# A change to a kernel

A Trainium2 kernel in raw Bass. Each change is traced through the code before it is run; then its result is given, and at the end why.

## The inputs

The reference program's inputs, by name, type and shape:

~~~text
x: float32 [16, 512, 128]
adj: float32 [512, 512]
L0_gnn_alpha_train: float32 [512]
L0_gnn_w: float32 [128, 128]
L0_gnn_d: float32 [128]
L0_gnn_fc_in_w: float32 [128, 128]
L0_gnn_fc_in_b: float32 [128]
L1_gnn_W1: float32 [128, 128]
L1_gnn_b1: float32 [128]
L1_gnn_W2: float32 [128, 128]
L1_gnn_b2: float32 [128]
~~~

## The kernel

This version passes the check below. Parts that the changes do not touch are left out, as marked.

~~~python
import math
import numpy as np
import concourse.bass as bass
from concourse import mybir
from contextlib import ExitStack
F32 = mybir.dt.float32
ALU = mybir.AluOpType
ACT = mybir.ActivationFunctionType
AX = mybir.AxisListType
P = 128
N = 512
T = N // P
D = 128
B = 16
C = B * D
STEPS = 8
BINOMIAL = [[math.comb(n, i) for i in range(STEPS + 1)] for n in range(STEPS + 1)]
DT = 1.0 / STEPS
LEAF = 16
LEVELS = [32, 64, 128, 256, 512]
EPS = 2.0 ** -24
LN_EPS = 1e-5
TINY = 1e-34
BIG = 1024.0
CHUNKS = 24
SWEEPS = 4
SMALLEST_SQUARE = 1e-36
STEEPEST = 1e18
CHAIN = 8
PANEL = 16
SPARK = 1e-16
STEP3 = 3
EULER_GROUPS = 127
NEWTON = 9
INV = 7
# ... lines 36 to 58 left out
    def __init__(self, eng, sem):
        self.eng, self.sem, self.n = eng, sem, 0
    def __call__(self, ins):
        self.post(ins)
        self.sync()
    def post(self, ins):
        ins.then_inc(self.sem, 1)
        self.n += 1
    def sync(self):
        self.eng.wait_ge(self.sem, self.n)
    def mark(self, ins):
        self.post(ins)
        return self.n
    def wait(self, number):
        self.eng.wait_ge(self.sem, number)
    def restart(self):
        self.sync()
        self.eng.sem_clear(self.sem)
        self.n = 0
def take(eng, sem):
    eng.wait_ge(sem, 1)
    eng.sem_clear(sem)
def wide(ap, n):
    return ap.unsqueeze(2).broadcast_to([ap.shape[0], ap.shape[1], n])
def eig_gnn(nc, x, adj, alpha, w, d, fcw, fcb, W1, b1, W2, b2, consts, out, stop=99):
    ctx = ExitStack()
    with ctx:
        def sb(name, shape):
            return ctx.enter_context(nc.sbuf_tensor(name, shape, F32))
        def sem(name):
            return ctx.enter_context(nc.semaphore(name))
        ps = [ctx.enter_context(nc.psum_tensor(f"ps{i}", [P, N], F32)) for i in range(8)]
        ident = sb("ident", [P, P + 1])
        iota = sb("iota", [P, N])
        G = sb("G", [P, STEPS, P])
# ... lines 94 to 98 left out
        lower = sb("lower", [P, P])
        before = sb("before", [P, T, N])
# ... lines 101 to 118 left out
        sparks = sb("sparks", [P, P, 2])
        swap = sb("swap", [2 * PANEL, 2 * PANEL])
        A = sb("A", [P, T, N])
        AsT = sb("AsT", [P, T, N])
        UR = sb("UR", [P, 2 * T * N])
        U = UR[:, 0:T * N].rearrange("p (t n) -> p t n", t=T)
        m3 = UR[:, T * N:2 * T * N].rearrange("p (t n) -> p t n", t=T)
        pairs = UR[:, :].rearrange("p (t n s) -> p t n s", t=T, s=2)
        flat = UR[:, :].rearrange("p (t m) -> p t m", t=T)
# ... lines 128 to 130 left out
        erow = sb("erow", [P, N + 2])
        am = sb("am", [P, N + 8])
        qrow = sb("qrow", [P, N])
        small = sb("small", [P, 64])
        NL = N // LEAF
# ... lines 136 to 172 left out
        x_ready = sem("x_ready")
        row_ready = sem("row_ready")
        root_ready = sem("root_ready")
        xm_ready = sem("xm_ready")
        r_ready = sem("r_ready")
        rq_ready = sem("rq_ready")
        yq_ready = sem("yq_ready")
        zq_ready = sem("zq_ready")
        unit_cleared = sem("unit_cleared")
        signs_ready = sem("signs_ready")
# ... lines 183 to 185 left out
        beta_ready = sem("beta_ready")
        u1_ready = sem("u1_ready")
        u_ready = sem("u_ready")
        y_done = sem("y_done")
        y0_ready = sem("y0_ready")
# ... lines 191 to 291 left out
        split = ctx.enter_context(nc.sbuf_tensor("split", [P, 4, 2 * T], BF16))
# ... lines 293 to 300 left out
        NPART = 3
# ... lines 302 to 309 left out
        def windows(b):
            wl = max(b, P)
            return [(w, wl, range(w // P, (w + wl) // P)) for w in range(0, N, wl)]
        def window(b, j):
            wl = max(b, P)
            w0 = j * P // wl * wl
            return slice(w0, w0 + wl)
        def while_leaves_left(eng, more, ready, sweep, after=None):
            left = eng.alloc_register("leaves_left")
            eng.wait_ge(ready, 1)
            eng.sem_clear(ready)
            with eng.Fori(0, CHUNKS):
                eng.reg_load(left, more[0:1, 0:1].bitcast(mybir.dt.int32))
                with eng.If_ne(left, 0):
                    with eng.Fori(0, SWEEPS):
                        sweep()
                    if after:
                        after()
                    take(eng, ready)
        NOTE = small[:, 23:24]
        S0, RN, Q, RQ, HK, RB, SG, GT, GZ, INVB, NINVB, U1, TMP, P0, BETAQ, RB0, HAL = (small[:, i:i + 1] for i in range(17))
        NA, CY = small[:, 44:49], small[:, 50:52]
        XN, N2, AL = (NA[:, i:i + 1] for i in (2, 3, 4))
        corr, y, z, ucN, tcol, y0, acorr, yq = (c4[:, i, :] for i in range(8))
        MB, SPART, MBS = small[:, 32:33], small[:, 33:34], small[:, 34:36]
# ... lines 335 to 337 left out
        def tiles_on(k):
            return slice((k + 1) // P, T)
        def window_of(k):
            tp = (k + 1) // P
            return tp, T - tp, (k + 1) % P
        def panels():
            for kb in range(PANEL, N - 1, PANEL):
                tp, n_on, pp = window_of(kb)
                if kb + 3 + n_on < N - 1:
                    yield kb, tp, n_on
        first_pair, current = [0] * N, [0] * N
        for i, (kb, tp, n_on) in enumerate(panels()):
# ... lines 350 to 352 left out
        def panel_stage(k):
            kb = k - k % PANEL
            if kb in panel_at and k - kb < 3 + panel_at[kb][2]:
                return (kb, k - kb) + panel_at[kb]
            return None
        def column_of(k, tiles, s):
            return pairs[:, tiles, k, s]
        def euler_units(k):
            return (0, 0) if k < 8 or k >= 3 * P - 1 else (0, 3) if k < 10 else (1, 1) if window_of(k)[1] > 2 else (0, 2)
        Mrow, AH = before, notafter
        Mt, M2t, M3t = AsT, m1, m2
        powers = [ident[:, 0:P]] + [h[:, (i // 4), 3 * N + (i % 4) * P:3 * N + (i % 4 + 1) * P] for i in range(STEPS)]
# ... lines 365 to 373 left out
        def place_leaf(eng, b):
            p0 = (b % per) * LEAF
            eng.dma_start(Vt[p0:p0 + LEAF, b // per, b * LEAF:(b + 1) * LEAF], Zq[b:b + 1, :, :]).then_inc(leaves_placed, 16)
# ... lines 377 to 422 left out
        def _(pe):
# ... lines 424 to 436 left out
            def spread(bank, column, t=0):
                for j in range(t, T):
                    last = nc.tensor.transpose(bank[:, j * P:(j + 1) * P], column[:, j:j + 1].broadcast_to([P, P]),
                                               ident[:, 0:P])
                return last
# ... lines 442 to 569 left out
            def reflected_product(k):
                tp, n_on, pp = window_of(k)
                if n_on >= 2:
                    pe.wait_ge(z_ready, k + 1)
                    nc.tensor.matmul(ps[1][:, 0:1], ones[:, :], SPART, start=True, stop=True).then_inc(s_ready, 1)
                else:
                    pe.wait_ge(zq_ready, k + 1)
                    pe.wait_ge(u_ready, k + 1)
                    nc.tensor.matmul(ps[1][:, 0:1], pairs[:, tp, k, 1:2].broadcast_to([P, P]), pairs[:, tp, k, 0:1],
                                     start=True, stop=True).then_inc(s_ready, 1)
            state = euler()
            adds_done = 0
            narrow_from = next(k for k in range(N) if window_of(k)[1] == 1)
            for k in range(N - 1):
# ... lines 584 to 589 left out
                def pivot_row():
                    if npend:
                        pe.wait_ge(r_ready, k)
                        nc.tensor.matmul(ps[4][:, 0:2 * npend], over(one), flat[:, tp, 2 * first:2 * k],
                                         start=True, stop=True).then_inc(pivot_row_ready, 1)
                if n_on == 1:
                    reflected_product(k - 1)
                pe.wait_ge(x_ready, k + 1)
                if n_on > 1:
# ... lines 599 to 602 left out
                    next(state, None)
                if k <= narrow_from:
                    pe.wait_ge(xm_ready, k + 1)
                if k:
                    pe.wait_ge(u_ready, k)
                    pe.wait_ge(zq_ready, k)
                for j in range(tp, T):
                    last = nc.tensor.matmul(ps[2][:, 0:2 * npend + 3], over(x_of(j)), flat[:, j, 2 * first:2 * k + 3],
                                            start=(j == tp), stop=(j == T - 1))
# ... lines 612 to 614 left out
                if n_on == 1:
                    if not final:
                        if current[k] != current[k - 1]:
                            pe.wait_ge(panel_added, adds_done)
                        nc.tensor.matmul(ps[3][:, 0:1], mats[current[k]][:, tp, tp * P:(tp + 1) * P], x_of(tp),
                                         start=True, stop=True).then_inc(y0_ready, 1)
                    pivot_row()
                for _ in range(euler_units(k)[1]):
                    next(state, None)
                stage = panel_stage(k)
# ... lines 625 to 655 left out
                    pe.wait_ge(y_done, k + 1)
                    nc.tensor.matmul(ps[3][:, 8:10], over(y[:, 0:1]), flat[:, tp, 2 * k + 1:2 * k + 3],
                                     start=True, stop=True).then_inc(cy_ready, 1)
            for _ in state:
                pass
            pe.wait_ge(diagonal_ready, 1)
            nc.tensor.matmul(ps[0][:, 0:1], ident[:, 0:1].broadcast_to([P, P]), small[:, 40:41], start=True, stop=True)
# ... lines 663 to 668 left out
            def count_left():
                take(pe, left_ready)
                nc.tensor.matmul(ps[0][0:1, 0:1], qs[:, 8:9], ones[0:NL, 0:1], start=True, stop=True).then_inc(left_summed, 1)
# ... lines 672 to 815 left out
        def _(pool):
# ... lines 817 to 833 left out
            def preparations():
                pool.wait_ge(weights_loaded, 16 * 8)
                ts(dcol[:, :], dcol[:, :], 0.0, 1.0, ALU.max, ALU.min).then_inc(constants_ready, 1)
                pool.wait_ge(gate_ready, 1)
                yield
                for j in range(T):
                    mine = slice(j * P, (j + 1) * P)
                    z.post(ts(Mrow[:, j, :], m1[:, j, :], c4[:, 14, j:j + 1], None, ALU.mult))
                    z(ts(offset_field[:, j, :], ident[:, 0:P], c4[:, 15, j:j + 1], None, ALU.mult))
                    last = tt(Mrow[:, j, mine], Mrow[:, j, mine], offset_field[:, j, :], ALU.add)
                    if j == T - 1:
                        last.then_inc(scaled_adj_ready, 1)
                    yield
                for _ in range(12):
                    yield
                pool.wait_ge(euler_stored, 16)
                tt(offset_cols, offset_cols, binomials, ALU.mult).then_inc(offsets_scaled, 1)
                for j in range(STEPS - 1, -1, -1):
                    for i in range(STEPS - j):
                        z(ts(cI[:, :], powers[i], DT * BINOMIAL[i + j][j], None, ALU.mult))
                        z(tt(terms[j], terms[j], cI[:, :], ALU.add))
                        yield
                nc.gpsimd.tensor_copy(small[:, 41:42], ones[:, 0:1]).then_inc(terms_ready, 1)
                yield
            setup = preparations()
            for k in range(N - 1):
                pool.wait_ge(root_ready, 2 * k + 2)
                z(ts(SG, AL, 0.0, 0.5, ALU.is_ge, ALU.subtract))
                tt(HAL, AL, SG, ALU.mult).then_inc(signs_ready, 1)
                z(ts(GZ, XN, 0.0, 0.5, ALU.is_le, ALU.subtract))
                tt(P0, GZ, SG, ALU.mult).then_inc(signs_ready, 1)
                ts(GT, XN, 0.0, None, ALU.is_gt).then_inc(signs_ready, 1)
                if window_of(k)[1] > 1:
                    pool.wait_ge(signs_ready, 3 * k + 3)
                    pool.wait_ge(beta_ready, k + 1)
                    z(tt(U1, AL, erow[:, k:k + 1], ALU.subtract))
                    tt(U1, U1, GT, ALU.mult).then_inc(u1_ready, 1)
                if k >= 4:
                    next(setup, None)
                if k % PANEL == PANEL - 1:
                    z.restart()
            z.restart()
# ... lines 876 to 884 left out
            def products():
                z.post(tt(zcos[:, :, :], Zr[:, :, :], over_rows(cos_r), ALU.mult))
                z(nc.gpsimd.tensor_copy(znsin[:, :, :], over_rows(nsin_r)))
                tt(zsin[:, :, :], Zr[:, :, :], over_rows(nsin_r), ALU.mult).then_inc(products_ready, 1)
            def finish_rotations():
                take(pool, carry_ready)
                z(tt(Zr[:, :, 1:LEAF], carry[:, :, 1:LEAF], over_rows(cos_r)[:, :, 0:LEAF - 1], ALU.mult))
                z.post(tt(Zr[:, :, 1:LEAF], Zr[:, :, 1:LEAF], zsin[:, :, 0:LEAF - 1], ALU.subtract))
                z(nc.gpsimd.tensor_copy(Zr[:, :, 0:1], carry[:, :, 0:1]))
                z.restart()
            def sweep():
                finish_rotations()
                nc.gpsimd.tensor_copy(rots[0:1, 2, LEAF - 1:LEAF], rots[0:1, 0, LEAF - 1:LEAF]).then_inc(rotations_applied, 1)
                take(pool, rotations_ready)
                products()
# ... lines 900 to 905 left out
        def _(act):
            def layernorm_scalar(done):
                for j in range(T):
                    act.wait_ge(centred_ready, done + j + 1)
                    nc.scalar.activation(m1w[:, :], hT[:, j * C:(j + 1) * C] if done else h[:, j, :],
                                         ACT.Square).then_inc(squares_ready, 1)
                    act.wait_ge(variances_ready, done + j + 1)
                    nc.scalar.activation(lnv[:, 1, :], lnv[:, 0, :], ACT.Sqrt).then_inc(deviations_ready, 1)
# ... lines 914 to 999 left out
            for k in range(N - 1):
# ... lines 1001 to 1005 left out
                    act.wait_ge(x_ready, k + 1)
                    nc.scalar.activation(column_of(k, slice(tp + 1, T), 0), column_of(k, slice(tp + 1, T), 1), ACT.Copy)
                    nc.scalar.activation(pairs[:, tp, k, 0:1], pairs[:, tp, k, 1:2], ACT.Copy, scale=below).then_inc(xm_ready, 1)
                act.wait_ge(dots_ready, k + 1)
                nc.scalar.activation(S0, ps[2][:, 2 * npend + 1:2 * npend + 2], ACT.Sqrt).then_inc(root_ready, 1)
                if npend:
                    nc.scalar.activation(NA, ps[2][:, 2 * npend - 2:2 * npend + 3], ACT.Copy).then_inc(root_ready, 1)
# ... lines 1013 to 1017 left out
                    nc.scalar.activation(pairs[:, tp - 1, k, 0:1], ident[:, 0:1], ACT.Copy, scale=0.0)
                if not final:
                    after = (k + 2) % P
                    if n_on > 1:
                        act.wait_ge(invb_ready, k + 1)
                        nc.scalar.activation(MB, below, ACT.Copy, scale=INVB).then_inc(mb_ready, 1)
                        act.wait_ge(y_done, k + 1)
# ... lines 1025 to 1034 left out
                        act.wait_ge(rq_ready, k + 1)
                        nc.scalar.activation(yq[:, 0:n_on], y[:, 0:n_on], ACT.Copy, scale=RQ).then_inc(yq_ready, 1)
                    act.wait_ge(u1_ready, k + 1)
                    nc.scalar.activation(pairs[:, tp, k, 0:1], ident[:, pp:pp + 1], ACT.Identity, scale=U1,
                                         bias=pairs[:, tp, k, 0:1]).then_inc(u_ready, 1)
                for _ in range(sum(euler_units(k))):
                    next(state, None)
                stage = panel_stage(k)
                if stage:
# ... lines 1044 to 1055 left out
            def sweep():
                take(act, shift_square_ready)
                nc.scalar.activation(qs[:, 1:2], qs[:, 0:1], ACT.Sqrt).then_inc(shift_root_ready, 1)
                take(act, pair_square_ready)
                nc.scalar.activation(qs[:, 3:4], qs[:, 2:3], ACT.Sqrt).then_inc(pair_root_ready, 1)
                take(act, sweep_squares_ready)
                nc.scalar.activation(roots[:, 1, :, :], roots[:, 0, :, :], ACT.Sqrt).then_inc(sweep_roots_ready, 1)
# ... lines 1063 to 1111 left out
        def _(dve):
# ... lines 1113 to 1159 left out
            h_.post(nc.vector.tensor_copy(column_of(0, slice(1, T), 1), A[:, 1:T, 0]))
            stt(out=pairs[:, 0, 0, 1:2], in0=A[:, 0, 0:1], scalar=lower[:, 0:1], in1=sparks[:, 1, 1:2],
                op0=ALU.mult, op1=ALU.add).then_inc(x_ready, 1)
            def corrections(out, tiles, n_on, first, npend, bank, space):
                swapped = bank[:, 0:2 * npend].rearrange("p (l s) -> p l s", s=2)[:, :, ::-1]
                if n_on == 1:
                    return h_.mark(stt(out=space[:, 0:2 * npend].rearrange("p (l s) -> p l s", s=2),
                                       in0=pairs[:, T - 1, first:first + npend, :], scalar=1.0, in1=swapped,
                                       op0=ALU.mult, op1=ALU.mult, accum_out=out[:, 0:1]))
                mine = space[:, 0:n_on * 2 * npend]
                h_(tt(mine.rearrange("p (t l s) -> p t l s", t=n_on, s=2), pairs[:, tiles, first:first + npend, :],
                      swapped.unsqueeze(1).broadcast_to([P, n_on, npend, 2]), ALU.mult))
                return h_.mark(nc.vector.tensor_reduce(out[:, 0:n_on], mine.rearrange("p (t l) -> p t l", t=n_on), AX.X, ALU.add))
            def next_reflected(k):
                tp, n_on, pp = window_of(k)
                on, here = slice(tp, T), slice(0, n_on)
                first, npend = first_pair[k], k - first_pair[k]
                mat = mats[current[k]]
                a1 = AH[:, on, k]
                if npend:
                    dve.wait_ge(pivot_row_ready, k)
                    h_.wait(corrections(acorr, on, n_on, first, npend, ps[4], am[:, 192:384]))
                    h_(tt(a1, mat[:, on, k + 1], acorr[:, here], ALU.add))
                else:
                    h_(nc.vector.tensor_copy(a1, mat[:, on, k + 1]))
                if k == N - 2:
                    return
                if n_on == 1:
                    h_.post(stt(out=z[:, here], in0=a1, scalar=erow[:, k:k + 1], in1=y[:, here], op0=ALU.mult, op1=ALU.subtract))
                else:
                    dve.wait_ge(yq_ready, k + 1)
                    stt(out=column_of(k, on, 1), in0=a1, scalar=BETAQ, in1=yq[:, here],
                        op0=ALU.mult, op1=ALU.subtract).then_inc(zq_ready, 1)
                    dve.wait_ge(zq_ready, k + 1)
                    dve.wait_ge(u_ready, k + 1)
                    stt(out=am[:, 508:508 + n_on], in0=column_of(k, on, 1), scalar=1.0, in1=column_of(k, on, 0),
                        op0=ALU.mult, op1=ALU.mult, accum_out=SPART).then_inc(z_ready, 1)
            narrow_from = next(k for k in range(N) if window_of(k)[1] == 1)
            state = {"panel": 0, "added": 0}
            def householder(k):
# ... lines 1200 to 1205 left out
                x_now, u_now = column_of(k, on, 1), column_of(k, on, 0)
                beta = erow[:, k:k + 1]
                below = lower[:, pp:pp + 1]
                dve.wait_ge(x_ready, k + 1)
                if k == narrow_from:
                    tt(u_now, x_now, below, ALU.mult).then_inc(xm_ready, 1)
                if k and window_of(k - 1)[1] > 1:
                    next_reflected(k - 1)
                stage = panel_stage(k)
                if stage:
# ... lines 1216 to 1228 left out
                    for i in range(n_on):
                        h_.post(stt(out=scratch[i][:, w], in0=mat[:, tp + i, w], scalar=1.0, in1=ps[0][:, w],
                                    op0=ALU.mult, op1=ALU.mult, accum_out=y0[:, i:i + 1]))
                if k:
                    dve.wait_ge(s_ready, k)
                    has_hk = h_.mark(ts(HK, ps[1][:, 0:1], RQ, -0.5, ALU.mult, ALU.mult))
                dve.wait_ge(root_ready, 2 * k + 1)
                inverse = h_.mark(nc.vector.reciprocal(RB0, S0))
                dve.wait_ge(root_ready, 2 * k + 2)
                if k:
                    tb, nb, _ = window_of(k - 1)
                    h_.wait(has_hk)
                    has_fix = h_.mark(stt(out=ps[2][:, 2 * npend - 1:2 * npend], in0=NA[:, 0:1], scalar=HK, in1=NA[:, 1:2],
                                          op0=ALU.mult, op1=ALU.add))
                    if nb == 1:
                        dve.wait_ge(u_ready, k)
                    stt(out=column_of(k - 1, slice(tb, T), 1), in0=column_of(k - 1, slice(tb, T), 0), scalar=HK,
                        in1=column_of(k - 1, slice(tb, T), 1), op0=ALU.mult, op1=ALU.add).then_inc(r_ready, 1)
                h_.wait(inverse)
                has_rn = h_.mark(stt(out=RN, in0=N2, scalar=RB0, in1=S0, op0=ALU.mult, op1=ALU.add))
                if npend and not final:
                    dve.wait_ge(r_ready, k)
                    h_.wait(has_fix)
                    has_corr = corrections(corr, on, n_on, first, npend, ps[2], am[:, 0:192])
                h_.wait(has_rn)
                has_rb = h_.mark(nc.vector.reciprocal(RB, RN))
                dve.wait_ge(signs_ready, 3 * k + 1)
                has_q = h_.mark(stt(out=Q, in0=RN, scalar=HAL, in1=N2, op0=ALU.mult, op1=ALU.add))
                if wide_now:
                    dve.wait_ge(signs_ready, 3 * k + 2)
                    h_.wait(has_rb)
                    stt(out=INVB, in0=P0, scalar=8.0, in1=RB, op0=ALU.mult, op1=ALU.mult).then_inc(invb_ready, 1)
                if not final:
                    if not wide_now:
                        dve.wait_ge(y0_ready, k + 1 - narrow_from)
                    source = y0[:, here] if wide_now else ps[3][:, here]
                    if npend:
                        h_.wait(has_corr)
                        tt(y[:, here], source, corr[:, here], ALU.add).then_inc(y_done, 1)
                    else:
                        h_.sync()
                        nc.vector.tensor_copy(y[:, here], source).then_inc(y_done, 1)
                if wide_now:
                    dve.wait_ge(y_done, k + 1)
                    h_.post(tt(CY[:, 1:2], y[:, 0:1], ident[:, pp:pp + 1], ALU.mult))
                    stt(out=am[:, 504:504 + n_on], in0=y[:, here], scalar=1.0, in1=x_now,
                        op0=ALU.mult, op1=ALU.mult, accum_out=CY[:, 0:1]).then_inc(y_ready, 1)
                    h_.wait(has_q)
                    nc.vector.reciprocal(RQ, Q).then_inc(rq_ready, 1)
                    h_.post(stt(out=NINVB, in0=P0, scalar=-8.0, in1=RB, op0=ALU.mult, op1=ALU.mult))
                    dve.wait_ge(xm_ready, k + 1)
                    dve.wait_ge(rq_ready, k + 1)
                    h_.post(ts(ucN[:, here], u_now, RQ, None, ALU.mult))
                    ts(beta, RN, P0, 2.0, ALU.mult, ALU.mult).then_inc(beta_ready, 1)
                    dve.wait_ge(beta_ready, k + 1)
                    h_.post(tt(BETAQ, beta, RQ, ALU.mult))
                else:
                    h_.wait(has_q)
                    has_rq = h_.mark(nc.vector.reciprocal(RQ, Q))
                    dve.wait_ge(signs_ready, 3 * k + 2)
                    h_.wait(has_rb)
                    has_invb = h_.mark(stt(out=NINVB, in0=P0, scalar=-8.0, in1=RB, op0=ALU.mult, op1=ALU.mult))
                    has_beta = h_.mark(ts(beta, RN, P0, 2.0, ALU.mult, ALU.mult))
                    if not final:
                        masks = lower[:, pp:pp + 2][:, ::-1]
                        h_.wait(has_rq)
                        h_.post(stt(out=ucN[:, 0:2], in0=x_now[:, 0:1].broadcast_to([P, 2]), scalar=RQ, in1=masks,
                                    op0=ALU.mult, op1=ALU.mult))
                        h_.wait(has_invb)
                        has_mb = h_.mark(ts(MBS, masks, NINVB, None, ALU.mult))
                        h_.wait(has_beta)
                        dve.wait_ge(signs_ready, 3 * k + 3)
                        stt(out=U1, in0=AL, scalar=beta, in1=GT, op0=ALU.subtract, op1=ALU.mult).then_inc(u1_ready, 1)
                        dve.wait_ge(y_done, k + 1)
                        h_.wait(has_mb)
                        h_.post(stt(out=tcol[:, 0:2], in0=MBS, scalar=y[:, 0:1], in1=sparks[:, (k + 2) % P, :],
                                    op0=ALU.mult, op1=ALU.subtract))
                    next_reflected(k)
                if final:
                    return
                dve.wait_ge(cy_ready, k + 1)
                h_.sync()
                has_tmp = h_.mark(stt(out=TMP, in0=NINVB, scalar=ps[3][:, 8:9], in1=ps[3][:, 9:10], op0=ALU.mult, op1=ALU.add))
                if not wide_now:
                    ts(x_now, z[:, here], RQ, None, ALU.mult).then_inc(zq_ready, 1)
                    h_.wait(has_tmp)
                    stt(out=pairs[:, tp, k + 1, :], in0=ucN[:, 0:2], scalar=TMP, in1=tcol[:, 0:2],
                        op0=ALU.mult, op1=ALU.subtract).then_inc(x_ready, 1)
                    return
                dve.wait_ge(t_ready, k + 1)
                h_.wait(has_tmp)
                on_next = tiles_on(k + 1)
                off = on_next.start - tp
                stt(out=column_of(k + 1, on_next, 1), in0=ucN[:, off:n_on], scalar=TMP, in1=tcol[:, off:n_on],
# ... lines 1323 to 1331 left out
                householder(k)
                if k % PANEL == PANEL - 1:
                    h_.restart()
            h_.post(nc.vector.memset(erow[:, N - 1:N + 2], 0.0))
            for j in range(T):
                first = max(j * P, 1)
                at, diagonal = slice(first - 1, (j + 1) * P - 1), junk[:, first:(j + 1) * P]
# ... lines 1339 to 1369 left out
            def magnitude(out, x):
                return nc.vector.scalar_tensor_tensor(out=out, in0=x, scalar=-1.0, in1=x, op0=ALU.mult, op1=ALU.max)
            U32 = mybir.dt.uint32
            R = NL
# ... lines 1374 to 1393 left out
            LEFT, REV, FWD, RF = S1(8), S1(9), S1(10), S1(11)
# ... lines 1395 to 1397 left out
            D_, E_ = Dq[:, 0:LEAF], Eq[:, 0:LEAF]
# ... lines 1399 to 1409 left out
            W_ = lambda i: qw[:, i, :]
# ... lines 1411 to 1413 left out
            V_ = lambda i: qv[:, i, 1:LEAF + 1]
            NEXT = lambda i: qv[:, i, 2:LEAF + 2]
            PREV = lambda i: qv[:, i, 0:LEAF]
# ... lines 1417 to 1420 left out
            XR, ROOTS, HALVES = roots[:, 0, :, :], roots[:, 1, :, :], roots[:, 2, :, :]
# ... lines 1422 to 1438 left out
            def picked(acc, arr, onehot, scratch):
                q.post(stt(out=scratch, in0=arr, scalar=1.0, in1=onehot, op0=ALU.mult, op1=ALU.mult, accum_out=acc))
            DL, _, EL, DL1, DIF, E4, _, SG1, SG2, DEN, TWO, NTWO, MR = (S1(i) for i in range(12, 25))
            NSIG = S1(25)
# ... lines 1443 to 1520 left out
            def pivots():
                for n, i in enumerate(range(LEAF - 2, -1, -1)):
                    inverse = q.mark(nc.vector.reciprocal(at(TV, i + 1), at(QV if n else AV, i + 1)))
                    two_by_two(2 * n)
                    q.wait(inverse)
                    pivot = q.mark(stt(out=at(QV, i), in0=at(TV, i + 1), scalar=at(NB, i), in1=at(AV, i),
                                       op0=ALU.mult, op1=ALU.add))
                    two_by_two(2 * n + 1)
                    q.wait(pivot)
# ... lines 1530 to 1625 left out
            def count_left():
                nc.vector.tensor_copy(S1(62), S1(61)).then_inc(left_ready, 1)
                take(dve, left_summed)
                nc.vector.tensor_copy(more_a[:, :], ps[0][0:1, 0:1]).then_inc(more_a_ready, 1)
                nc.vector.tensor_copy(more_g[:, :], ps[0][0:1, 0:1]).then_inc(more_g_ready, 1)
                nc.vector.tensor_copy(more_p[:, :], ps[0][0:1, 0:1]).then_inc(more_p_ready, 1)
                nc.vector.tensor_copy(more_d[:, :], ps[0][0:1, 0:1]).then_inc(more_d_ready, 1)
# ... lines 1633 to 1639 left out
            L = lambda i: lanes[:, i, :]
# ... lines 1641 to 1644 left out
            def own_value(dst, src):
                for j in range(T):
                    g.post(stt(out=junk[:, j * P:(j + 1) * P], in0=src[:, j * P:(j + 1) * P], scalar=1.0,
                               in1=ident[:, 0:P], op0=ALU.mult, op1=ALU.mult, accum_out=dst[:, j:j + 1]))
                g.sync()
            sg, ae2, u = qrow, am[:, 0:N], U_row
            ORG = small[:, 20:21]
            OWN, LOWOWN, OWNPEN = own_m[:, 0, :], own_m[:, 1, :], own_m[:, 2, :]
# ... lines 1653 to 1665 left out
            CHANGED = small[:, 28:29]
# ... lines 1667 to 1748 left out
                def close_pairs(which):
                    g.post(tt(t1, ds, before_of(12), ALU.subtract))
                    g(tt(t2, z2, before_of(4), ALU.add))
                    g.post(tt(t1, t1, t1, ALU.mult))
                    g(tt(t2, t2, t2, ALU.mult))
                    g.post(tt(t1, t1, z2, ALU.mult))
                    g(tt(each(t2), each(t2), wide(tol2, b), ALU.mult))
                    g(tt(t1, t1, before_of(4), ALU.mult))
                    g(tt(t1, t1, t2, ALU.is_le))
                    g(tt(which, t1, pv, ALU.mult))
                def rotate_pairs():
                    g.post(nc.vector.tensor_tensor_scan(zz, fl, z2, 0.0, ALU.mult, ALU.add))
                    g(nc.vector.tensor_tensor_scan(w, fl, zd, 0.0, ALU.mult, ALU.add))
                    g(nc.vector.reciprocal(rz, zz))
                    g(tt(t1, w, rz, ALU.mult))
                    g(tt(t1, t1, ds, ALU.subtract))
                    g(tt(t1, t1, fl, ALU.mult))
                    g(tt(dp, t1, ds, ALU.add))
                    close_pairs(newfl)
                    g(tt(t1, newfl, fl, ALU.not_equal))
                    g(nc.vector.tensor_reduce(CHANGED, t1, AX.X, ALU.max))
# ... lines 1770 to 1855 left out
                def shifted(origin):
                    g(stt(out=far, in0=nact, scalar=-BIG / 3, in1=origin, op0=ALU.mult, op1=ALU.add))
                    for j in range(T):
                        win = window(b, j)
                        g.post(stt(out=Dm[:, j, :], in0=dall[:, win], scalar=far[:, j:j + 1], in1=pen[:, win],
                                   op0=ALU.subtract, op1=ALU.add))
                    g.sync()
# ... lines 1863 to 1898 left out
                def distances():
                    g.post(tt(a_, t4, gR, ALU.add))
                    g(tt(bb, t4, nlast, ALU.mult))
                    g.post(tt(bb, gL, bb, ALU.subtract))
                    g(tt(x2, a_, nlast, ALU.mult))
                    g.post(tt(H, a_, bb, ALU.mult))
                    g(tt(x2, bb, x2, ALU.subtract))
                    g(tt(rhoH, H, rho4, ALU.mult))
# ... lines 1907 to 2011 left out
_INS = ["x", "adj", "L0_gnn_alpha_train", "L0_gnn_w", "L0_gnn_d", "L0_gnn_fc_in_w", "L0_gnn_fc_in_b",
        "L1_gnn_W1", "L1_gnn_b1", "L1_gnn_W2", "L1_gnn_b2"]
STOP = 99
def kernel(**inputs):
# ... lines 2016 to 2019 left out
    for name in _INS:
        a = np.ascontiguousarray(inputs[name])
        arrays[f"in_{name}"] = a
        args.append(nc.dram_tensor(f"in_{name}", a.shape, mybir.dt.from_np(a.dtype), kind="ExternalInput").ap())
    for name, table in shape_constants().items():
        a = np.ascontiguousarray(table, dtype=np.float32)
        arrays[name] = a
        consts[name] = nc.dram_tensor(name, a.shape, F32, kind="ExternalInput").ap()
    out = nc.dram_tensor("out_0", (B, N, D), F32, kind="ExternalOutput").ap()
# ... lines 2029 to 2032 left out
~~~

## The check

Each version is built for the chip and then run in the instruction-level simulator with its race detector on. The run must end, and the outputs must be finite and agree with the reference within bounds. A version can fail by a data race, a semaphore race, a deadlock, NaN or inf, wrong values, a read of memory that it has not written, or a refusal by the build. The simulator fills memory that was never written with NaN and refuses most reads of bytes that still belong to an earlier tile.

## Change 1, to the kernel above

~~~diff
--- before.py
+++ after.py
@@ -176,6 +176,8 @@
         xm_ready = sem("xm_ready")
         r_ready = sem("r_ready")
         rq_ready = sem("rq_ready")
+        ucn_ready = sem("ucn_ready")
+        bq_ready = sem("bq_ready")
         yq_ready = sem("yq_ready")
         zq_ready = sem("zq_ready")
         unit_cleared = sem("unit_cleared")
@@ -358,7 +360,7 @@
         def column_of(k, tiles, s):
             return pairs[:, tiles, k, s]
         def euler_units(k):
-            return (0, 0) if k < 8 or k >= 3 * P - 1 else (0, 3) if k < 10 else (1, 1) if window_of(k)[1] > 2 else (0, 2)
+            return (0, 1, 0) if 8 <= k < 3 * P - 1 else (0, 0, 0)
         Mrow, AH = before, notafter
         Mt, M2t, M3t = AsT, m1, m2
         powers = [ident[:, 0:P]] + [h[:, (i // 4), 3 * N + (i % 4) * P:3 * N + (i % 4 + 1) * P] for i in range(STEPS)]
@@ -574,8 +576,7 @@
                     nc.tensor.matmul(ps[1][:, 0:1], ones[:, :], SPART, start=True, stop=True).then_inc(s_ready, 1)
                 else:
                     pe.wait_ge(zq_ready, k + 1)
-                    pe.wait_ge(u_ready, k + 1)
-                    nc.tensor.matmul(ps[1][:, 0:1], pairs[:, tp, k, 1:2].broadcast_to([P, P]), pairs[:, tp, k, 0:1],
+                    nc.tensor.matmul(ps[1][:, 0:2], z[:, 0:1].broadcast_to([P, P]), flat[:, tp, 2 * k:2 * k + 4:3],
                                      start=True, stop=True).then_inc(s_ready, 1)
             state = euler()
             adds_done = 0
@@ -592,7 +593,7 @@
                         pe.wait_ge(r_ready, k)
                         nc.tensor.matmul(ps[4][:, 0:2 * npend], over(one), flat[:, tp, 2 * first:2 * k],
                                          start=True, stop=True).then_inc(pivot_row_ready, 1)
-                if n_on == 1:
+                if k == narrow_from:
                     reflected_product(k - 1)
                 pe.wait_ge(x_ready, k + 1)
                 if n_on > 1:
@@ -603,9 +604,10 @@
                     next(state, None)
                 if k <= narrow_from:
                     pe.wait_ge(xm_ready, k + 1)
+                    if k:
+                        pe.wait_ge(zq_ready, k)
                 if k:
                     pe.wait_ge(u_ready, k)
-                    pe.wait_ge(zq_ready, k)
                 for j in range(tp, T):
                     last = nc.tensor.matmul(ps[2][:, 0:2 * npend + 3], over(x_of(j)), flat[:, j, 2 * first:2 * k + 3],
                                             start=(j == tp), stop=(j == T - 1))
@@ -618,6 +620,8 @@
                             pe.wait_ge(panel_added, adds_done)
                         nc.tensor.matmul(ps[3][:, 0:1], mats[current[k]][:, tp, tp * P:(tp + 1) * P], x_of(tp),
                                          start=True, stop=True).then_inc(y0_ready, 1)
+                    if k > narrow_from:
+                        reflected_product(k - 1)
                     pivot_row()
                 for _ in range(euler_units(k)[1]):
                     next(state, None)
@@ -656,6 +660,8 @@
                     pe.wait_ge(y_done, k + 1)
                     nc.tensor.matmul(ps[3][:, 8:10], over(y[:, 0:1]), flat[:, tp, 2 * k + 1:2 * k + 3],
                                      start=True, stop=True).then_inc(cy_ready, 1)
+                for _ in range(euler_units(k)[2]):
+                    next(state, None)
             for _ in state:
                 pass
             pe.wait_ge(diagonal_ready, 1)
@@ -844,7 +850,7 @@
                     if j == T - 1:
                         last.then_inc(scaled_adj_ready, 1)
                     yield
-                for _ in range(12):
+                for _ in range(17):
                     yield
                 pool.wait_ge(euler_stored, 16)
                 tt(offset_cols, offset_cols, binomials, ALU.mult).then_inc(offsets_scaled, 1)
@@ -863,12 +869,15 @@
                 z(ts(GZ, XN, 0.0, 0.5, ALU.is_le, ALU.subtract))
                 tt(P0, GZ, SG, ALU.mult).then_inc(signs_ready, 1)
                 ts(GT, XN, 0.0, None, ALU.is_gt).then_inc(signs_ready, 1)
-                if window_of(k)[1] > 1:
+                if k < N - 2:
+                    pool.wait_ge(beta_ready, k + 1)
                     pool.wait_ge(signs_ready, 3 * k + 3)
-                    pool.wait_ge(beta_ready, k + 1)
                     z(tt(U1, AL, erow[:, k:k + 1], ALU.subtract))
                     tt(U1, U1, GT, ALU.mult).then_inc(u1_ready, 1)
+                    pool.wait_ge(rq_ready, k + 1)
+                    tt(BETAQ, erow[:, k:k + 1], RQ, ALU.mult).then_inc(bq_ready, 1)
                 if k >= 4:
+                    next(setup, None)
                     next(setup, None)
                 if k % PANEL == PANEL - 1:
                     z.restart()
@@ -1006,6 +1015,8 @@
                     act.wait_ge(x_ready, k + 1)
                     nc.scalar.activation(column_of(k, slice(tp + 1, T), 0), column_of(k, slice(tp + 1, T), 1), ACT.Copy)
                     nc.scalar.activation(pairs[:, tp, k, 0:1], pairs[:, tp, k, 1:2], ACT.Copy, scale=below).then_inc(xm_ready, 1)
+                for _ in range(euler_units(k - 1)[2] if k else 0):
+                    next(state, None)
                 act.wait_ge(dots_ready, k + 1)
                 nc.scalar.activation(S0, ps[2][:, 2 * npend + 1:2 * npend + 2], ACT.Sqrt).then_inc(root_ready, 1)
                 if npend:
@@ -1018,6 +1029,10 @@
                     nc.scalar.activation(pairs[:, tp - 1, k, 0:1], ident[:, 0:1], ACT.Copy, scale=0.0)
                 if not final:
                     after = (k + 2) % P
+                    if n_on == 1:
+                        act.wait_ge(rq_ready, k + 1)
+                        act.wait_ge(y_done, k + 1)
+                        nc.scalar.activation(yq[:, 0:1], y[:, 0:1], ACT.Copy, scale=RQ).then_inc(yq_ready, 1)
                     if n_on > 1:
                         act.wait_ge(invb_ready, k + 1)
                         nc.scalar.activation(MB, below, ACT.Copy, scale=INVB).then_inc(mb_ready, 1)
@@ -1037,7 +1052,7 @@
                     act.wait_ge(u1_ready, k + 1)
                     nc.scalar.activation(pairs[:, tp, k, 0:1], ident[:, pp:pp + 1], ACT.Identity, scale=U1,
                                          bias=pairs[:, tp, k, 0:1]).then_inc(u_ready, 1)
-                for _ in range(sum(euler_units(k))):
+                for _ in range(sum(euler_units(k)[0:2])):
                     next(state, None)
                 stage = panel_stage(k)
                 if stage:
@@ -1160,15 +1175,20 @@
             h_.post(nc.vector.tensor_copy(column_of(0, slice(1, T), 1), A[:, 1:T, 0]))
             stt(out=pairs[:, 0, 0, 1:2], in0=A[:, 0, 0:1], scalar=lower[:, 0:1], in1=sparks[:, 1, 1:2],
                 op0=ALU.mult, op1=ALU.add).then_inc(x_ready, 1)
-            def corrections(out, tiles, n_on, first, npend, bank, space):
+            def sums(out, tiles, n_on, first, npend, bank, space):
                 swapped = bank[:, 0:2 * npend].rearrange("p (l s) -> p l s", s=2)[:, :, ::-1]
                 if n_on == 1:
                     return h_.mark(stt(out=space[:, 0:2 * npend].rearrange("p (l s) -> p l s", s=2),
                                        in0=pairs[:, T - 1, first:first + npend, :], scalar=1.0, in1=swapped,
-                                       op0=ALU.mult, op1=ALU.mult, accum_out=out[:, 0:1]))
+                                       op0=ALU.mult, op1=ALU.mult, accum_out=out[:, 0:1])), None
                 mine = space[:, 0:n_on * 2 * npend]
-                h_(tt(mine.rearrange("p (t l s) -> p t l s", t=n_on, s=2), pairs[:, tiles, first:first + npend, :],
-                      swapped.unsqueeze(1).broadcast_to([P, n_on, npend, 2]), ALU.mult))
+                return h_.mark(tt(mine.rearrange("p (t l s) -> p t l s", t=n_on, s=2), pairs[:, tiles, first:first + npend, :],
+                                  swapped.unsqueeze(1).broadcast_to([P, n_on, npend, 2]), ALU.mult)), mine
+            def reduced(out, products, n_on):
+                number, mine = products
+                if n_on == 1:
+                    return number
+                h_.wait(number)
                 return h_.mark(nc.vector.tensor_reduce(out[:, 0:n_on], mine.rearrange("p (t l) -> p t l", t=n_on), AX.X, ALU.add))
             def next_reflected(k):
                 tp, n_on, pp = window_of(k)
@@ -1178,18 +1198,17 @@
                 a1 = AH[:, on, k]
                 if npend:
                     dve.wait_ge(pivot_row_ready, k)
-                    h_.wait(corrections(acorr, on, n_on, first, npend, ps[4], am[:, 192:384]))
+                    h_.wait(reduced(acorr, sums(acorr, on, n_on, first, npend, ps[4], am[:, 192:384]), n_on))
                     h_(tt(a1, mat[:, on, k + 1], acorr[:, here], ALU.add))
                 else:
                     h_(nc.vector.tensor_copy(a1, mat[:, on, k + 1]))
                 if k == N - 2:
                     return
-                if n_on == 1:
-                    h_.post(stt(out=z[:, here], in0=a1, scalar=erow[:, k:k + 1], in1=y[:, here], op0=ALU.mult, op1=ALU.subtract))
-                else:
-                    dve.wait_ge(yq_ready, k + 1)
-                    stt(out=column_of(k, on, 1), in0=a1, scalar=BETAQ, in1=yq[:, here],
-                        op0=ALU.mult, op1=ALU.subtract).then_inc(zq_ready, 1)
+                dve.wait_ge(yq_ready, k + 1)
+                dve.wait_ge(bq_ready, k + 1)
+                stt(out=z[:, 0:1] if n_on == 1 else column_of(k, on, 1), in0=a1, scalar=BETAQ, in1=yq[:, here],
+                    op0=ALU.mult, op1=ALU.subtract).then_inc(zq_ready, 1)
+                if n_on > 1:
                     dve.wait_ge(zq_ready, k + 1)
                     dve.wait_ge(u_ready, k + 1)
                     stt(out=am[:, 508:508 + n_on], in0=column_of(k, on, 1), scalar=1.0, in1=column_of(k, on, 0),
@@ -1206,10 +1225,10 @@
                 x_now, u_now = column_of(k, on, 1), column_of(k, on, 0)
                 beta = erow[:, k:k + 1]
                 below = lower[:, pp:pp + 1]
-                dve.wait_ge(x_ready, k + 1)
                 if k == narrow_from:
+                    dve.wait_ge(x_ready, k + 1)
                     tt(u_now, x_now, below, ALU.mult).then_inc(xm_ready, 1)
-                if k and window_of(k - 1)[1] > 1:
+                if k:
                     next_reflected(k - 1)
                 stage = panel_stage(k)
                 if stage:
@@ -1229,41 +1248,41 @@
                     for i in range(n_on):
                         h_.post(stt(out=scratch[i][:, w], in0=mat[:, tp + i, w], scalar=1.0, in1=ps[0][:, w],
                                     op0=ALU.mult, op1=ALU.mult, accum_out=y0[:, i:i + 1]))
+                dve.wait_ge(root_ready, 2 * k + 1)
+                inverse = h_.mark(nc.vector.reciprocal(RB0, S0))
+                h_.wait(inverse)
+                dve.wait_ge(root_ready, 2 * k + 2)
+                has_rn = h_.mark(stt(out=RN, in0=N2, scalar=RB0, in1=S0, op0=ALU.mult, op1=ALU.add))
                 if k:
+                    tb, nb, _ = window_of(k - 1)
                     dve.wait_ge(s_ready, k)
                     has_hk = h_.mark(ts(HK, ps[1][:, 0:1], RQ, -0.5, ALU.mult, ALU.mult))
-                dve.wait_ge(root_ready, 2 * k + 1)
-                inverse = h_.mark(nc.vector.reciprocal(RB0, S0))
-                dve.wait_ge(root_ready, 2 * k + 2)
-                if k:
-                    tb, nb, _ = window_of(k - 1)
                     h_.wait(has_hk)
-                    has_fix = h_.mark(stt(out=ps[2][:, 2 * npend - 1:2 * npend], in0=NA[:, 0:1], scalar=HK, in1=NA[:, 1:2],
-                                          op0=ALU.mult, op1=ALU.add))
-                    if nb == 1:
-                        dve.wait_ge(u_ready, k)
+                    has_fix = h_.mark(stt(out=ps[2][:, 2 * npend - 1:2 * npend], in0=NA[:, 0:1], scalar=HK,
+                                          in1=NA[:, 1:2] if nb > 1 else ps[1][:, 1:2], op0=ALU.mult, op1=ALU.add))
                     stt(out=column_of(k - 1, slice(tb, T), 1), in0=column_of(k - 1, slice(tb, T), 0), scalar=HK,
-                        in1=column_of(k - 1, slice(tb, T), 1), op0=ALU.mult, op1=ALU.add).then_inc(r_ready, 1)
-                h_.wait(inverse)
-                has_rn = h_.mark(stt(out=RN, in0=N2, scalar=RB0, in1=S0, op0=ALU.mult, op1=ALU.add))
+                        in1=column_of(k - 1, slice(tb, T), 1) if nb > 1 else z[:, 0:1],
+                        op0=ALU.mult, op1=ALU.add).then_inc(r_ready, 1)
                 if npend and not final:
                     dve.wait_ge(r_ready, k)
                     h_.wait(has_fix)
-                    has_corr = corrections(corr, on, n_on, first, npend, ps[2], am[:, 0:192])
+                    products = sums(corr, on, n_on, first, npend, ps[2], am[:, 0:192])
                 h_.wait(has_rn)
                 has_rb = h_.mark(nc.vector.reciprocal(RB, RN))
+                if npend and not final:
+                    has_corr = reduced(corr, products, n_on)
                 dve.wait_ge(signs_ready, 3 * k + 1)
                 has_q = h_.mark(stt(out=Q, in0=RN, scalar=HAL, in1=N2, op0=ALU.mult, op1=ALU.add))
                 if wide_now:
+                    h_.wait(has_rb)
                     dve.wait_ge(signs_ready, 3 * k + 2)
-                    h_.wait(has_rb)
                     stt(out=INVB, in0=P0, scalar=8.0, in1=RB, op0=ALU.mult, op1=ALU.mult).then_inc(invb_ready, 1)
                 if not final:
-                    if not wide_now:
-                        dve.wait_ge(y0_ready, k + 1 - narrow_from)
                     source = y0[:, here] if wide_now else ps[3][:, here]
                     if npend:
                         h_.wait(has_corr)
+                        if not wide_now:
+                            dve.wait_ge(y0_ready, k + 1 - narrow_from)
                         tt(y[:, here], source, corr[:, here], ALU.add).then_inc(y_done, 1)
                     else:
                         h_.sync()
@@ -1271,52 +1290,46 @@
                 if wide_now:
                     dve.wait_ge(y_done, k + 1)
                     h_.post(tt(CY[:, 1:2], y[:, 0:1], ident[:, pp:pp + 1], ALU.mult))
+                    dve.wait_ge(x_ready, k + 1)
                     stt(out=am[:, 504:504 + n_on], in0=y[:, here], scalar=1.0, in1=x_now,
                         op0=ALU.mult, op1=ALU.mult, accum_out=CY[:, 0:1]).then_inc(y_ready, 1)
                     h_.wait(has_q)
                     nc.vector.reciprocal(RQ, Q).then_inc(rq_ready, 1)
-                    h_.post(stt(out=NINVB, in0=P0, scalar=-8.0, in1=RB, op0=ALU.mult, op1=ALU.mult))
+                    has_ninvb = h_.mark(stt(out=NINVB, in0=P0, scalar=-8.0, in1=RB, op0=ALU.mult, op1=ALU.mult))
+                    ts(beta, RN, P0, 2.0, ALU.mult, ALU.mult).then_inc(beta_ready, 1)
+                    dve.wait_ge(rq_ready, k + 1)
                     dve.wait_ge(xm_ready, k + 1)
-                    dve.wait_ge(rq_ready, k + 1)
-                    h_.post(ts(ucN[:, here], u_now, RQ, None, ALU.mult))
-                    ts(beta, RN, P0, 2.0, ALU.mult, ALU.mult).then_inc(beta_ready, 1)
-                    dve.wait_ge(beta_ready, k + 1)
-                    h_.post(tt(BETAQ, beta, RQ, ALU.mult))
+                    ts(ucN[:, here], u_now, RQ, None, ALU.mult).then_inc(ucn_ready, 1)
                 else:
-                    h_.wait(has_q)
-                    has_rq = h_.mark(nc.vector.reciprocal(RQ, Q))
                     dve.wait_ge(signs_ready, 3 * k + 2)
                     h_.wait(has_rb)
-                    has_invb = h_.mark(stt(out=NINVB, in0=P0, scalar=-8.0, in1=RB, op0=ALU.mult, op1=ALU.mult))
-                    has_beta = h_.mark(ts(beta, RN, P0, 2.0, ALU.mult, ALU.mult))
-                    if not final:
-                        masks = lower[:, pp:pp + 2][:, ::-1]
-                        h_.wait(has_rq)
-                        h_.post(stt(out=ucN[:, 0:2], in0=x_now[:, 0:1].broadcast_to([P, 2]), scalar=RQ, in1=masks,
-                                    op0=ALU.mult, op1=ALU.mult))
-                        h_.wait(has_invb)
-                        has_mb = h_.mark(ts(MBS, masks, NINVB, None, ALU.mult))
-                        h_.wait(has_beta)
-                        dve.wait_ge(signs_ready, 3 * k + 3)
-                        stt(out=U1, in0=AL, scalar=beta, in1=GT, op0=ALU.subtract, op1=ALU.mult).then_inc(u1_ready, 1)
-                        dve.wait_ge(y_done, k + 1)
-                        h_.wait(has_mb)
-                        h_.post(stt(out=tcol[:, 0:2], in0=MBS, scalar=y[:, 0:1], in1=sparks[:, (k + 2) % P, :],
-                                    op0=ALU.mult, op1=ALU.subtract))
-                    next_reflected(k)
-                if final:
-                    return
+                    has_ninvb = h_.mark(stt(out=NINVB, in0=P0, scalar=-8.0, in1=RB, op0=ALU.mult, op1=ALU.mult))
+                    ts(beta, RN, P0, 2.0, ALU.mult, ALU.mult).then_inc(beta_ready, 1)
+                    if final:
+                        return
+                    h_.wait(has_q)
+                    nc.vector.reciprocal(RQ, Q).then_inc(rq_ready, 1)
+                    masks = lower[:, pp:pp + 2][:, ::-1]
+                    h_.wait(has_ninvb)
+                    has_mb = h_.mark(tt(MBS, masks, NINVB.broadcast_to([P, 2]), ALU.mult))
+                    dve.wait_ge(rq_ready, k + 1)
+                    dve.wait_ge(x_ready, k + 1)
+                    stt(out=ucN[:, 0:2], in0=x_now[:, 0:1].broadcast_to([P, 2]), scalar=RQ, in1=masks,
+                        op0=ALU.mult, op1=ALU.mult).then_inc(ucn_ready, 1)
+                    h_.wait(has_mb)
+                    dve.wait_ge(y_done, k + 1)
+                    has_tcol = h_.mark(stt(out=tcol[:, 0:2], in0=MBS, scalar=y[:, 0:1], in1=sparks[:, (k + 2) % P, :],
+                                           op0=ALU.mult, op1=ALU.subtract))
                 dve.wait_ge(cy_ready, k + 1)
-                h_.sync()
+                h_.wait(has_ninvb)
                 has_tmp = h_.mark(stt(out=TMP, in0=NINVB, scalar=ps[3][:, 8:9], in1=ps[3][:, 9:10], op0=ALU.mult, op1=ALU.add))
+                h_.wait(has_tmp)
+                dve.wait_ge(ucn_ready, k + 1)
                 if not wide_now:
-                    ts(x_now, z[:, here], RQ, None, ALU.mult).then_inc(zq_ready, 1)
-                    h_.wait(has_tmp)
                     stt(out=pairs[:, tp, k + 1, :], in0=ucN[:, 0:2], scalar=TMP, in1=tcol[:, 0:2],
                         op0=ALU.mult, op1=ALU.subtract).then_inc(x_ready, 1)
                     return
                 dve.wait_ge(t_ready, k + 1)
-                h_.wait(has_tmp)
                 on_next = tiles_on(k + 1)
                 off = on_next.start - tp
                 stt(out=column_of(k + 1, on_next, 1), in0=ucN[:, off:n_on], scalar=TMP, in1=tcol[:, off:n_on],
@@ -1332,6 +1345,7 @@
                 householder(k)
                 if k % PANEL == PANEL - 1:
                     h_.restart()
+            next_reflected(N - 2)
             h_.post(nc.vector.memset(erow[:, N - 1:N + 2], 0.0))
             for j in range(T):
                 first = max(j * P, 1)
~~~

### Trace

1. Hunks in order.
 - Adds `ucn_ready` and `bq_ready`.
 - `euler_units` becomes a triple, one unit per step for k = 8..382.
 - The narrow `reflected_product` makes two columns of `ps[1]` from `z` and loses its `u_ready` wait.
 - PE calls it before `x_ready` only at `narrow_from`, and after the y0 matmul later. The `zq_ready` wait before the dots remains for k <= `narrow_from`.
 - Pool padding goes from 12 to 17 yields, with two `next(setup)` per step. Pool computes U1 for all k < N-2, and BETAQ.
 - ACT writes `yq` in narrow steps too.
 - `corrections` splits into `sums` and `reduced`.
 - `next_reflected` writes `z` (narrow) or column k (wide).
 - `householder`: the `x_ready` wait moves later, RN moves earlier, the fix reads `ps[1][:, 1:2]` in narrow steps, and beta, ucN and RQ are reordered.
 - The last `next_reflected(N - 2)` moves after the loop.

2. Narrow boundary. `window_of(383)` gives tp = 384//128 = 3, n_on = 1, so `narrow_from` = 383. At k = 383 PE calls `reflected_product(382)`, n_on = 2, the SPART branch. At k = 384 it calls `reflected_product(383)`. `flat[:, tp, 766:770:3]` names columns 766 and 769, which are u of 383 and x of 384. So `ps[1][:,0]` is z·u and `ps[1][:,1]` is z·x of the present step. At k = 510 the columns are 1018 and 1021, inside 1024. The shapes agree.

3. Does the narrow fix get the right value? The pair (k-1, slot 1) now still holds x of k-1 during the dots, so `NA[:, 1:2]` is unusable. `in1=NA[:, 1:2] if nb > 1 else ps[1][:, 1:2]` replaces it with z·x, and `HK * NA[:, 0:1]` is added. The column itself is rebuilt from `z[:, 0:1]`. The stt has one PSUM tensor input, `ps[1]`, with `NA` in SBUF. This closes.

4. Removed narrow waits. PE has done `pe.wait_ge(u_ready, k)` before the dots, and `reflected_product(k-1)` follows on the same queue, so the product's read of u is covered. DVE's r instruction follows `s_ready` k, which carries that order. Its write over x of k-1 also follows PE's dots, since matmuls complete in program order. `z` is rewritten in the next step, after DVE has waited `s_ready` k and `r_ready` k. `ps[1]` is rewritten only after a later `zq_ready`, behind the waited `has_fix`. These hold.

5. New narrow semaphores, k = 400. Pool waits `beta_ready` 401 and `rq_ready` 401, then posts `u1_ready` and `bq_ready` 401. ACT waits `rq_ready` and `y_done` 401 and posts `yq_ready`. DVE waits `yq_ready` 401 and `bq_ready` 401 in `householder(401)`. PE's pivot row 400 precedes that. No cycle appears. At k = 510 pool skips both; `next_reflected(510)` returns before either wait; `final` posts beta and returns. The counts match. RQ is rewritten by DVE only after both readers posted, BETAQ after the z instruction is behind `s_ready`.

6. Pool setup. Gate, four tiles and 17 padding yields make 22, so `euler_stored` is reached on call 23, at k = 4 + 11 = 15. Formerly it was call 18, k = 21. PE has issued 8 units by k = 15, against 30 by k = 21 before. Whether `euler_stored` needs more than that lies in `euler`, which is left out, so no verdict rests here.

7. `sums` and `reduced`. For n_on = 4, the products stay in `am[:, 0:192]` while `RB` is computed, and `h_.wait(number)` precedes the reduce. For n_on = 1 the mark belongs to the accumulating stt. `has_corr` is waited before y, and its number also covers the earlier y0 posts. The removed `h_.sync()` before TMP is replaced by `has_ninvb` and `ucn_ready`; `has_tmp`, a later number, covers `tcol`. No gap there.

8. The wide reorder of beta and ucN. The old order was
 `h_.post(ts(ucN[:, here], u_now, RQ, None, ALU.mult))`
 then `ts(beta, ...).then_inc(beta_ready, 1)`.
 The new order is `ts(beta, ...).then_inc(beta_ready, 1)`, `dve.wait_ge(rq_ready, k + 1)`, `dve.wait_ge(xm_ready, k + 1)`, then `ts(ucN[:, here], u_now, RQ, None, ALU.mult).then_inc(ucn_ready, 1)`. The question is who writes `u_now` after beta. `u_now` is `column_of(k, on, 0)`, which includes `pairs[:, tp, k, 0:1]`.

9. The writer chain at k = 0. Tiles 0..3, pp = 1. DVE completes beta, `beta_ready` = 1. Pool waits `beta_ready` 1 and its own `signs_ready` 3, computes U1 and posts `u1_ready` = 1. ACT waits `u1_ready` 1 and runs the Identity activation with `out = pairs[:, 0, 0, 0:1]`, bias the same bytes. DVE's ucN reads those bytes. Before, ucN preceded beta on DVE's strict FIFO, so `beta_ready` covered the read. Now the increment comes first.

10. Does another wait order ACT's write behind ucN? Printed ACT waits are `invb_ready`, `y_done`, `rq_ready` and `u1_ready`, all posted from DVE work before ucN or derived from beta. `ucn_ready` is new, its only waiter in the diff is `dve.wait_ge(ucn_ready, k + 1)`, and unchanged unseen ACT lines cannot name it. DVE's next post after ucN is on TMP and x of k+1, which ACT cannot need before u of k: PE's dots of k+1 wait on `u_ready`. The waits DVE makes before ucN (`rq_ready`, `xm_ready`) order nothing after it. The Trainium skill's overview calls unsynced concurrent access by independent engines a real hazard. The pair is unordered in all wide steps, k = 0 to 382. In values, a late read would put beta's correction into ucN at the pivot.

11. Is the narrow branch alike? Its beta also precedes ucN, but ucN reads `x_now`, slot 1, while ACT writes slot 0. Distinct bytes, so no conflict.

12. Weighing: the narrow rewiring checks out; the euler pacing is not visible. The read of `u_now` by ucN against ACT's u update, both on `pairs[:, tp, k, 0:1]`, lost its ordering and arises already at k = 0. In usual timing the read probably finishes first, so values and hangs are less likely symptoms; a detector of unordered accesses should report it. The forecast is a data race.

Verdict before the run: it fails with a data race (chance of passing: 14 in 100).

### Result

The version failed with a data race.

~~~text
RaceCondition: Single-core race (core 0)
WRITE(UR) without proper synchronization with prior op READ(UR) which is DVE instruction #49, but this WRITE is only synchronized with DVE instructions through #48.
Prior Instruction I-25743 : DVE TensorScalarPtr wait:S[xm_ready]>=1 out=[dt.float32@c4_set+12:[[64, 128], [1, 4]]] in=[dt.float32@UR_set:[[4096, 128], [1024, 4]], dt.float32@small_set+3:[[64, 128], [1, 1]]] op0=AluOpType.mult reverse0=False op1=AluOpType.bypass reverse1=False apply_transpose=False is_tensor_scalar_addr=False is_scalar_tensor_tensor=False is_tensor_tensor_scan=False negate_second_output=False  update:S[ucn_ready]++1
Current Instruction I-17886 : ACT Activation wait:S[u1_ready]>=1 out=[dt.float32@UR_set:[[4096, 128], [1, 1]]] in=[dt.float32@ident_set+1:[[129, 128], [1, 1]], dt.float32@UR_set:[[4096, 128], [1, 1]], dt.float32@small_set+11:[[64, 128], [1, 1]], 0] func=ActivationFunctionType.Identity  update:S[u_ready]++1
~~~

## Trying a fix

Steps 8 to 10 found this: the prior READ(UR), DVE instruction #49, is ucN posting `ucn_ready`; the WRITE(UR) is ACT's Identity after `u1_ready` 1, covered only through #48, beta. A repair can hold that write behind `ucn_ready` in wide steps; waiting on ACT keeps beta early.

~~~diff
--- before.py
+++ after.py
@@ -1050,4 +1050,6 @@
                         act.wait_ge(rq_ready, k + 1)
                         nc.scalar.activation(yq[:, 0:n_on], y[:, 0:n_on], ACT.Copy, scale=RQ).then_inc(yq_ready, 1)
+                    if n_on > 1:
+                        act.wait_ge(ucn_ready, k + 1)
                     act.wait_ge(u1_ready, k + 1)
                     nc.scalar.activation(pairs[:, tp, k, 0:1], ident[:, pp:pp + 1], ACT.Identity, scale=U1,
~~~

`ucn_ready` k+1 is posted by the very read that raced, so ACT's write follows it in every wide step. ucN needs `rq_ready` and `xm_ready`, both posted without this activation, so no cycle arises; DVE waits on each ucN count itself, so later increments stay ordered. Narrow steps read slot 1 and need nothing. The main risk is the left-out `euler` pacing against the earlier `euler_stored` wait, which the race may have hidden. Chance of passing: 80 in 100.

The patched version deadlocked.

~~~text
DeadlockException: Deadlock detected!
simulate(): machine quiescent with 31 timeline(s) still parked — deadlock:
  core 0 I-10175: parked on SemWait { wait: SyncWait { sync_type: semaphore, id: 180, ant_name: Some("euler_stored"), wait_mode: sem_ge_imm, wait_value: Some(16), wait_reg: None }, receive_overhead_ns: 35 }
  core 0 I-10176: parked on DeviceAcquire { device: Engine { engine: Pool, component: WAIT_STAGE }, role: OTHER, parts: DeviceParts { mask: 65535, mode: 0 } }
  core 0 I-10178: parked on DeviceAcquire { device: Engine { engine: Pool, component: WAIT_STAGE }, role: OTHER, parts: DeviceParts { mask: 65535, mode: 0 } }
  core 0 I-10180: parked on DeviceAcquire { device: Engine { engine: Pool, component: WAIT_STAGE }, role: OTHER, parts: DeviceParts { mask: 65535, mode: 0 } }
[cut]
~~~

### A second try, on top of the first

The race is gone; a second fault that it hid now shows. The cut message parks I-10175 on `euler_stored` >= 16, with the Pool engine's wait stage held. With 17 padding yields and two `next(setup, None)` per step, pool reaches that wait on call 23, k = 4 + 11 = 15. `euler_units` has then let PE issue about 9 units and ACT finish 8; later steps need signs from pool, so the missing units never come. The old code waited on call 18, k = 21, with 30 ACT units reachable. Likely the left-out `euler` needs more units than 9 for its store. The padding is at fault: it has to delay the wait until 30 units are reachable, k - 7 = 30, so k = 37, call 67: 61 yields.

~~~diff
--- before.py
+++ after.py
@@ -851,5 +851,5 @@
                         last.then_inc(scaled_adj_ready, 1)
                     yield
-                for _ in range(17):
+                for _ in range(61):
                     yield
                 pool.wait_ge(euler_stored, 16)
~~~

Call 6 + 61 = 67 falls at k = 4 + 33 = 37, where ACT can reach 30 units, as many as in the passing kernel. The 36 term yields are then over and `terms_ready` comes at k = 55, after fewer units than the 102 of the old order, so terms should not come late. Risks are a left-out unit that wants `offsets_scaled` just before that point, a store needing PE's unit 32, and a third hidden fault. Chance of passing: 77 in 100.

The patched version passed the check.

The patched version passed; it was not run on a chip. `ucn_ready` cures the race and adds a wait of ACT on DVE in wide steps. The deadlock is cured by a later Pool wait, which gives up the early setup: k = 37 instead of 15. The second try says the padding "has to delay the wait until 30 units are reachable", but 30 is the passing kernel's figure. The need lies in the left-out `euler`, so 61 is a guess that held.

## Why change 1 failed

Two rules decide it. A write must be ordered behind the completion of an earlier read of its bytes; this comes from the message and the code. The passing kernel issued ucN before beta on the same in-order DVE queue, so the chain from `beta_ready` covered the read. The new wait names the increment that sits on the read itself.

The second fault was hidden by the first. An engine may wait in its queue only for work that can finish without its own later instructions. Pool waits for the euler store inside the same loop that supplies the signs for each next step. Fewer units per step and more setup calls per step both brought that wait forward, measured in units. Before, the padding and the old unit counts kept it late enough.

A chip has the same gap behind the race. The Trainium skill's architecture overview says engines run independently and unsynced access to the same memory is a real hazard. A late read would scale the already corrected pivot. How often timing would expose it was not run.

The trace in hindsight. Steps 8 to 10 decided the first failure. Step 5 is false where it says "Pool waits `beta_ready` 401 and `rq_ready` 401, then posts `u1_ready` and `bq_ready` 401". Pool posts `u1_ready` after `beta_ready` and its own `signs_ready`, before it waits `rq_ready`; only `bq_ready` follows that wait. The counts there stand, and step 9 has the order right. Step 10's list of printed ACT waits is incomplete: the same loop also waits on `x_ready` and `dots_ready`, but neither is posted after ucN of its step, so the finding stands. Step 6 named the pacing and compared 8 units with 30, but gave no verdict because `euler` is left out. The first try's run settled that doubt: with the race cured, the wait deadlocked. Step 12 weighed hangs as less likely; that held for the first failure only. The narrow rewiring of steps 2 to 5 and 11 stands unchanged in the patched version, whose pass supports it in the simulator only.

To carry over. When a read is moved behind the increment that lets another engine overwrite its bytes, follow that increment through every relay to the writer, and check that some wait on the way still covers the read. When work is paced by loop steps, recount what the other engines can finish before each wait inside the loop.
